# A change to a kernel

A Trainium2 kernel in Tile. Each change is traced through the code before it is run; then its result is given, and at the end why.

## The inputs

From the reference program:

~~~python
kernel_name = 'mk_gnn_preln_d1_gnn_r8_08bc4e'
_drawn_inputs = setup_inputs
def setup_inputs(seed: int=0):
    np.random.seed(seed)
    _w = jnp.asarray
    def _rec_inputs():
        import jax
        import jax.numpy as jnp
        _gk = jax.random.key(seed)
        x = -0.0003713 + 1 * jax.random.normal(jax.random.fold_in(_gk, 1), (12500, 128), jnp.float32)
        _s = jax.random.randint(jax.random.fold_in(_gk, 2), (200000,), 0, 12500, jnp.int32)
        _d = jax.random.randint(jax.random.fold_in(_gk, 3), (200000,), 0, 12500, jnp.int32)
        _loop = jnp.arange(12500, dtype=jnp.int32)
        src = jnp.concatenate([_s, _d, _loop])
        dst = jnp.concatenate([_d, _s, _loop])
        _o = jnp.argsort(dst, stable=True)
        src = src[_o]
        dst = dst[_o]
        edge_attr_48 = -4.21973e-05 + 0.999841 * jax.random.normal(jax.random.fold_in(_gk, 12), (412500, 48), jnp.float32)
        return (x, src, dst, edge_attr_48)
    x, src, dst, edge_attr_48 = _rec_inputs()
    def _L0_gnn_setup():
        import jax, jax.numpy as jnp
        import numpy as np
        N_NODES = 12500
        N_EDGES = 200000
        NODE_DIM = 128
        EDGE_DIM = 48
        GLOBAL_DIM = 64
        N_GRAPHS = 64
        HIDDEN = 256
        key = jax.random.key(seed)
        ks = jax.random.split(key, 9)
        nodes = jax.random.normal(ks[0], (N_NODES, NODE_DIM), dtype=jnp.float32)
        edges = jax.random.normal(ks[1], (N_EDGES, EDGE_DIM), dtype=jnp.float32)
        edge_index = jax.random.randint(ks[2], (2, N_EDGES), 0, N_NODES, dtype=jnp.int64)
        batch = jnp.sort(jax.random.randint(ks[3], (N_NODES,), 0, N_GRAPHS, dtype=jnp.int64))
        graph_globals = jax.random.normal(ks[4], (N_GRAPHS, GLOBAL_DIM), dtype=jnp.float32)
        in_dim = NODE_DIM + EDGE_DIM + GLOBAL_DIM
        s1 = 1.0 / np.sqrt(in_dim)
        s2 = 1.0 / np.sqrt(HIDDEN)
        W1 = jax.random.uniform(ks[5], (in_dim, HIDDEN), minval=-s1, maxval=s1, dtype=jnp.float32)
        b1 = jax.random.uniform(ks[6], (HIDDEN,), minval=-s1, maxval=s1, dtype=jnp.float32)
        W2 = jax.random.uniform(ks[7], (HIDDEN, NODE_DIM), minval=-s2, maxval=s2, dtype=jnp.float32)
        b2 = jax.random.uniform(ks[8], (NODE_DIM,), minval=-s2, maxval=s2, dtype=jnp.float32)
        return {'nodes': nodes, 'edges': edges, 'edge_index': edge_index, 'batch': batch, 'graph_globals': graph_globals, 'W1': W1, 'b1': b1, 'W2': W2, 'b2': b2}
    _L0_gnn_all = _L0_gnn_setup()
    _L0_gnn_in = {k: v for k, v in _L0_gnn_all.items() if k in ('graph_globals', 'W1', 'b1', 'W2', 'b2')}
    del _L0_gnn_all
    return {'x': x, 'src': src, 'dst': dst, 'edge_attr_48': edge_attr_48, 'L0_gnn_graph_globals': _L0_gnn_in['graph_globals'], 'L0_gnn_W1': _L0_gnn_in['W1'], 'L0_gnn_b1': _L0_gnn_in['b1'], 'L0_gnn_W2': _L0_gnn_in['W2'], 'L0_gnn_b2': _L0_gnn_in['b2']}
def setup_inputs(seed=0):
    import zlib
    import numpy as np
    out = dict(_drawn_inputs(seed))
    spreads = {}
    factors = {'L0_gnn_b1': 4.149}
    for name, (base, spread) in spreads.items():
        noise = np.random.default_rng([zlib.crc32(name.encode()), seed]).standard_normal(out[name].shape)
        drawn = base * np.exp(spread * noise) if base else spread * noise
        out[name] = jnp.asarray(drawn.astype(out[name].dtype))
    for name, factor in factors.items():
        out[name] = (out[name] * factor).astype(out[name].dtype)
    return out
~~~

## The kernel

This version passes the check below. Lines that stand in the diff are not repeated here, as marked.

~~~python
from contextlib import ExitStack
import concourse.bass as bass
import concourse.tile as tile
from concourse import mybir
from concourse.bass import ds
from concourse._compat import with_exitstack
F32 = mybir.dt.float32
I32 = mybir.dt.int32
AF = mybir.ActivationFunctionType
OP = mybir.AluOpType
AX = mybir.AxisListType
DVE = mybir.EngineType.DVE
PSUM = bass.MemoryType.PSUM
P = 128
EPS = 1e-5
@with_exitstack
def kernel_body(
    ctx: ExitStack,
    tc: tile.TileContext,
    x: bass.AP,
    dst: bass.AP,
    edge_attr: bass.AP,
    graph_globals: bass.AP,
    W1: bass.AP,
    b1: bass.AP,
    W2: bass.AP,
    b2: bass.AP,
    out: bass.AP,
):
    nc = tc.nc
    N, D = x.shape
    E, DE = edge_attr.shape
    G = graph_globals.shape[1]
    H = W1.shape[1]
    NH = H // P
    HI = 64
# ... lines 37 to 65 stand in the diff
        assert N % (4 * P) % 2 == 0 and N % (4 * P) <= 2 * P
        blocks.append((0, N % (4 * P) // 2, 2))
        n0 = N % (4 * P)
    while n0 < N:
        r = 4 if N - n0 > 4 * P else 2
# ... lines 71 to 94 stand in the diff
    w2 = const.tile([P, NH, D], F32)
    b1_sb = const.tile([P, NH], F32)
# ... lines 97 to 107 stand in the diff
        k = m - m % 16
# ... lines 109 to 211 stand in the diff
            xv = xt.rearrange("p r d -> p (r d)")[:, :r * D]
            for p0, p1 in by_rows(m):
                nc.sync.dma_start(xv[p0:p1], rows_of(x, a + p0 * r, p1 - p0, r))
            xs[j] = xt
# ... lines 216 to 222 stand in the diff
                nc.vector.bn_aggr(mv[:m, q, :], st[:m, q, :])
            scale[j] = st, mv
# ... lines 225 to 237 stand in the diff
        def plus_b2(j):
            a, m, r = blocks[j]
            xb = mp.tile([P, 4, D], F32, name="xb", bufs=4)
            nc.gpsimd.tensor_tensor(xb[:m, :r], xs[j][:m, :r], b2_sb[:m, None, :].to_broadcast([m, r, D]), OP.add)
            xbs[j] = xb
        def normal(j):
            a, m, r = blocks[j]
            xn = mp.tile([P, 4, D], F32, name="xn")
            for q in range(r):
                nc.scalar.activation(xn[:m, q], xs[j][:m, q], AF.Relu,
                                     bias=shift[j][:m, q:q + 1], scale=scale[j][:m, q:q + 1])
            ht[j] = xn
        def turn(j):
            a, m, r = blocks[j]
            pt = ps_t.tile([P, 512], F32, name="pt")
            for q in range(r):
                nc.tensor.transpose(pt[:, q * m:(q + 1) * m], ht[j][:m, q], ident[:m, :m])
            ht[j] = pt
        def keep(j):
            a, m, r = blocks[j]
            hT = mp.tile([P, 4 * P], F32, name="hT")
            nc.scalar.copy(hT[:, :m * r].rearrange("d (p r) -> d r p", r=r),
                           ht[j][:, :m * r].rearrange("d (r p) -> d r p", r=r))
            ht[j] = hT
        def bank(j, h):
            n = blocks[j][1] * blocks[j][2]
            small = n <= 256
            if h == 0 or not small:
                banks[j] = ps_h.tile([P, 512], F32, name="ph")
            return n, small, banks[j][:, 256 * h * small:256 * h * small + n]
        def first_h(j):
            for h in range(NH):
                n, small, ph = bank(j, h)
# ... lines 271 to 295 stand in the diff
            for h in range(NH):
                nc.scalar.activation(hids[j][:, h, :r, :m], hids.pop((j, h)).rearrange("h (p r) -> h r p", r=r),
# ... lines 298 to 317 stand in the diff
            nc.gpsimd.dma_start(w1a[HI:K2], W1[D:D + DE])
            nc.gpsimd.dma_start(w1u, W1[D + DE:D + DE + G])
            with nc.allow_non_contiguous_dma(reason="a few hundred numbers, once"):
                nc.gpsimd.dma_start(b1_sb, b1.rearrange("(a p) -> p a", p=P))
                nc.gpsimd.dma_start(u, graph_globals[0:1].rearrange("a g -> g a"))
# ... lines 323 to 473 stand in the diff
                           skip_runtime_bounds_check_because="clamped to 0..1 on the chip")
    with tc.If(isbad >= 1):
        WA = HI
        BA = 100
        assert N % BA == 0
        with tc.tile_pool(name="any", bufs=1) as ap, tc.tile_pool(
            name="ps_any", bufs=1, space=PSUM
        ) as pp:
            lo_row = ap.tile([1, NCH + 1], I32, name="lo_row")
            hi_row = ap.tile([1, NCH + 1], I32, name="hi_row")
            nc.gpsimd.memset(aggT, 0.0)
            def limits(df, rows, c0):
                sp = ap.tile([P, 2], F32, name="sp")
                nc.vector.tensor_reduce(sp[:rows, 0:1], df, AX.X, OP.min)
                nc.vector.tensor_reduce(sp[:rows, 1:2], df, AX.X, OP.max)
                nc.vector.tensor_scalar(sp[:rows], sp[:rows], 0.0, float(N - 1), OP.max, OP.min)
                for s, row in ((0, lo_row), (1, hi_row)):
                    pr = pp.tile([1, P], F32, name="pr")
                    nc.tensor.transpose(pr[:, :rows], sp[:rows, s:s + 1], ident[:rows, :rows])
                    nc.vector.tensor_copy(row[:, c0:c0 + rows], pr[:, :rows])
                return sp
            for c0 in range(0, NCH, P):
                rows = min(P, NCH - c0)
                di = ap.tile([P, CE], I32, name="di2")
                nc.sync.dma_start(di[:rows], dst[c0 * CE:(c0 + rows) * CE].rearrange("(c e) -> c e", e=CE))
                df = ap.tile([P, CE], F32, name="df2")
                nc.vector.tensor_copy(df[:rows], di[:rows])
                sp = limits(df[:rows], rows, c0)
                nc.vector.tensor_scalar(df[:rows], df[:rows], sp[:rows, 0:1], None, OP.subtract)
                dv = df.rearrange("c (p t) -> c t p", t=T)
                for t in range(T):
                    pt = pp.tile([P, P], F32, name="pt2")
                    nc.tensor.transpose(pt[:, :rows], dv[:rows, t, :], ident[:rows, :rows])
                    nc.scalar.copy(rel[:, c0:c0 + rows, t], pt[:, :rows])
            ta = NCH * CE
            d1 = ap.tile([1, TAIL], I32, name="d1")
            nc.sync.dma_start(d1, dst[None, ta:E])
            f1 = ap.tile([1, TAIL], F32, name="f1")
            nc.vector.tensor_copy(f1, d1)
            sp = limits(f1, 1, NCH)
            nc.vector.tensor_scalar(f1, f1, sp[0:1, 0:1], None, OP.subtract)
            for t in range(T):
                pt = pp.tile([P, P], F32, name="pt2")
                nc.tensor.transpose(pt[:TP, :1], f1.rearrange("c (p t) -> c t p", t=T)[:, t, :], ident[:1, :1])
                nc.scalar.copy(relt[:TP, t:t + 1], pt[:TP, :1])
            def windows(e, r_view, c, k):
                lo, hi = [nc.values_load(row[0:1, c], min_val=0, max_val=N - 1,
                                         skip_runtime_bounds_check_because="clamped to 0..N-1 on the chip")
                          for row in (lo_row, hi_row)]
                r = ap.tile([P, T], F32, name="r")
                nc.vector.tensor_scalar(r[:k], r_view, float(WA), None, OP.add)
                with tc.For_i(lo, hi + 1, WA) as at:
# ... lines 526 to 532 stand in the diff
                        nc.tensor.matmul(ps, e[:k, t * DE:(t + 1) * DE], oh[:k, t, :],
                                         start=(t == 0), stop=(t == T - 1))
                    to = aggT[:DE, ds(at + BEFORE, WA)]
                    nc.vector.tensor_tensor(to, to, ps, OP.add)
            with tc.For_i(0, NCH, 1) as c:
# ... lines 538 to 546 stand in the diff
                st = ap.tile([P, 6], F32, name="st2")
                mv = ap.tile([P, 2], F32, name="mv2")
                sc = ap.tile([P, 1], F32, name="sc2")
                sh = ap.tile([P, 1], F32, name="sh2")
                nc.vector.bn_stats(st[:BA], xt[:BA])
                nc.vector.bn_aggr(mv[:BA], st[:BA])
                nc.scalar.activation(sc[:BA], mv[:BA, 1:2], AF.Sqrt, bias=eps[:BA])
                nc.vector.reciprocal(sc[:BA], sc[:BA])
                nc.vector.scalar_tensor_tensor(sh[:BA], mv[:BA, 0:1], -1.0, sc[:BA], OP.mult, OP.mult)
                xn = ap.tile([P, D], F32, name="xn2")
                nc.scalar.activation(xn[:BA], xt[:BA], AF.Relu, bias=sh[:BA], scale=sc[:BA])
                pt = pp.tile([P, P], F32, name="pt2")
                nc.tensor.transpose(pt[:, :BA], xn[:BA], ident[:BA, :BA])
# ... lines 560 to 566 stand in the diff
                    nc.tensor.matmul(ph, w1h[:, h * P:(h + 1) * P], hT, start=True, stop=False)
                    nc.tensor.matmul(ph, w1a[:DE, h * P:(h + 1) * P], ag[:DE], start=False, stop=True)
                    nc.scalar.activation(hid[:, h], ph, AF.Relu, bias=bias[:, h:h + 1])
                po = pp.tile([P, D], F32, name="po2")
                for h in range(NH):
                    nc.tensor.matmul(po[:BA], hid[:, h], w2[:, h], start=(h == 0), stop=(h == NH - 1))
                ot = ap.tile([P, D], F32, name="ot2")
                nc.vector.tensor_tensor(ot[:BA], po[:BA], xt[:BA], OP.add)
                nc.vector.tensor_tensor(ot[:BA], ot[:BA], b2_sb[:BA], OP.add)
                nc.sync.dma_start(out[ds(a, BA)], ot[:BA])
_INS = ["x", "dst", "edge_attr_48", "L0_gnn_graph_globals", "L0_gnn_W1", "L0_gnn_b1", "L0_gnn_W2", "L0_gnn_b2"]
_OUTS = [((12500, 128), "float32")]
def kernel(**inputs):
    import numpy as _np
    import concourse.bacc as _bacc
    import concourse.tile as _tile
    from concourse import mybir as _mybir
    from concourse.bass_utils import run_bass_kernel_spmd as _run
    nc = _bacc.Bacc("TRN2", target_bir_lowering=False, num_devices=1)
    arrays, args = {}, []
    for name in _INS:
        a = _np.ascontiguousarray(inputs[name])
        arrays[f"in_{name}_dram"] = a
        args.append(nc.dram_tensor(f"in_{name}_dram", a.shape, _mybir.dt.from_np(a.dtype), kind="ExternalInput").ap())
    for i, (shape, dtype) in enumerate(_OUTS):
        dt = _mybir.dt.from_np(_np.dtype(dtype))
        args.append(nc.dram_tensor(f"out_{i}_dram", shape, dt, kind="ExternalOutput").ap())
    with _tile.TileContext(nc) as tc:
        kernel_body(tc, *args)
    r = _run(nc, [arrays], core_ids=[0])
    got = tuple(r.results[0][f"out_{i}_dram"] for i in range(len(_OUTS)))
    return got[0]
~~~

## The check

Each version is built for the chip and then run in the instruction-level simulator with its race detector on. The run must end, and the outputs must be finite and agree with the reference within bounds. A version can fail by a data race, a semaphore race, a deadlock, NaN or inf, wrong values, a read of memory that it has not written, or a refusal by the build. The simulator fills memory that was never written with NaN and refuses most reads of bytes that still belong to an earlier tile. Tile gives a tile its slot at its first write; tiles of one tag take their slots in the order in which the code first writes them, while other ready work may be reordered; a deadlock over slots is found when the kernel is built.

## Change 1, to the kernel above

~~~diff
--- before.py
+++ after.py
@@ -37,29 +37,31 @@
     K2 = HI + DE
     T = 6
     CE = P * T
-    CG = 3
-    GE = CG * CE
     W = 32
-    BEFORE, STEP = 40, 24
-    WG = STEP * (CG - 1) + W
+    CH = P // W
+    CS = 2 * CH
+    ES = CS * CE
+    BEFORE, SECOND, WP = 118, 102, 116
+    WG = SECOND + WP
     NCH = E // CE
-    NGF = NCH // CG
+    NSF = NCH // CS
     TAIL = E - NCH * CE
-    assert NCH % CG == 0 and TAIL % T == 0 and 0 < TAIL
+    NS = NSF + 1
+    assert NCH == NSF * CS + 1 and TAIL % T == 0 and 0 < TAIL
     TP = TAIL // T
-    NG = NGF + 1
     PER = 11
-    SPAN = GE * N * PER // E
+    SPAN = ES * N * PER // E
     EACH = -(-SPAN // PER)
-    NGP = -(-NG // PER) * PER
-    HALF = GE * N // (2 * E)
+    NSP = -(-NS // PER) * PER
+    HALF = (2 * CH + 1) * CE * N // (2 * E)
+    LAST = (2 * NCH - 1) * CE * N // (2 * E)
     SLACK = 47
-    def centre(g):
-        return SPAN * (g // PER) + EACH * (g % PER) + HALF
-    def low(g):
-        return max(0, min(N - 1, centre(g) - SLACK))
-    def high(g):
-        return max(0, min(N - 1, centre(g) + SLACK))
+    def centre(s):
+        return SPAN * (s // PER) + EACH * (s % PER) + HALF if s < NSF else LAST
+    def low(s):
+        return max(0, min(N - 1, centre(s) - SLACK))
+    def high(s):
+        return max(0, min(N - 1, centre(s) + SLACK))
     blocks = []
     n0 = 0
     if N % (4 * P):
@@ -71,24 +73,23 @@
         blocks.append((n0, P, r))
         n0 += r * P
     NBL = len(blocks)
-    NS = NG // 2
-    assert NG % 2 == 0
-    ready = [max(g for g in range(NG) if low(g) - BEFORE < a + m * r) // 2 for a, m, r in blocks]
-    parts = [(0, 30)]
+    ready = [max(s for s in range(NS) if low(s) - BEFORE < a + m * r) for a, m, r in blocks]
+    parts = [(0, 4 * CS)]
     while parts[-1][0] + parts[-1][1] < NCH:
         c0 = parts[-1][0] + parts[-1][1]
-        parts.append((c0, min(126, NCH - c0)))
+        parts.append((c0, min(P, NCH - c0)))
     const = ctx.enter_context(tc.tile_pool(name="const", bufs=1))
     rel = const.tile([P, NCH, T], F32)
     relt = const.tile([P, T], F32)
-    aggT = const.tile([DE, N + BEFORE + HI], F32)
-    at_i = const.tile([1, NGP], I32)
+    aggT = const.tile([HI + DE, N + WG], F32)
+    at_i = const.tile([1, NSP], I32)
     bad = const.tile([1, 1], I32)
     ident = const.tile([P, P], F32)
-    iota = const.tile([P, HI], F32)
-    ones = const.tile([P, 1], F32)
+    iota = const.tile([P, P], F32)
+    ones = const.tile([P, P], F32)
     eps = const.tile([P, 1], F32)
     over = const.tile([P, 1], F32)
+    overp = const.tile([P, 1], F32)
     w1h = const.tile([D, H], F32)
     w1a = const.tile([P, H], F32)
     w1u = const.tile([G, H], F32)
@@ -97,11 +98,11 @@
     u = const.tile([G, 1], F32)
     b2_sb = const.tile([P, D], F32)
     bias = const.tile([P, NH], F32)
-    def load_edges(e, c0, n):
+    def load_edges(e, c, n):
         nc.sync.dma_start(
-            e[:, :n], edge_attr[c0 * CE:(c0 + n) * CE].rearrange("(c p t) d -> p c (t d)", p=P, t=T))
+            e[:, :n], edge_attr[c * CE:(c + n) * CE].rearrange("(c p t) d -> p c (t d)", p=P, t=T))
     def load_tail(e):
-        nc.sync.dma_start(e[:TP, 0], edge_attr[NCH * CE:E].rearrange("(p t) d -> p (t d)", t=T))
+        nc.sync.dma_start(e[:TP], edge_attr[NCH * CE:E].rearrange("(p t) d -> p (t d)", t=T))
     def rows_of(ap, a, m, r):
         return ap[a:a + m * r].rearrange("(p r) d -> p (r d)", r=r)
     def by_rows(m):
@@ -109,103 +110,167 @@
         return [(0, k)] + ([(k, m)] if k < m else [])
     fast = ExitStack()
     with fast:
-        ep = fast.enter_context(tc.tile_pool(name="edges", bufs=14))
-        ohp = fast.enter_context(tc.tile_pool(name="oh", bufs=4))
+        ep = fast.enter_context(tc.tile_pool(name="edges", bufs=22))
+        ohp = fast.enter_context(tc.tile_pool(name="oh", bufs=3))
         dp = fast.enter_context(tc.tile_pool(name="dst", bufs=2))
         xp = fast.enter_context(tc.tile_pool(name="x", bufs=4))
         mp = fast.enter_context(tc.tile_pool(name="mlp", bufs=2))
-        ps_agg = fast.enter_context(tc.tile_pool(name="ps_agg", bufs=1, space=PSUM))
+        ps_agg = fast.enter_context(tc.tile_pool(name="ps_agg", bufs=2, space=PSUM))
+        ps_p = fast.enter_context(tc.tile_pool(name="ps_p", bufs=2, space=PSUM))
         ps_t = fast.enter_context(tc.tile_pool(name="ps_t", bufs=1, space=PSUM))
         ps_h = fast.enter_context(tc.tile_pool(name="ps_h", bufs=2, space=PSUM))
         ps_o = fast.enter_context(tc.tile_pool(name="ps_o", bufs=1, space=PSUM))
         one = fast.enter_context(tc.tile_pool(name="once", bufs=1))
-        NACC = 4
-        acc = [ps_agg.tile([P, 512], F32, name=f"ps{i}") for i in range(NACC)]
-        NCK = 2 * len(parts) + 2
+        NCK = 4 * len(parts) + 2
         chk = one.tile([P, NCK + 1], F32)
-        offrow = one.tile([1, 126], F32)
-        off = one.tile([126, 1], F32)
-        mids = one.tile([1, NGP], I32)
-        cen = one.tile([1, NGP], F32)
-        dev = one.tile([1, NGP], F32)
-        devc = one.tile([1, NGP], F32)
-        edges, onehots, xs, scale, shift, xbs, ht, hids, pos, outs = ({} for _ in range(10))
-        banks, dsts, reps = {}, {}, {}
+        cen = one.tile([1, NSP], F32)
+        dev = one.tile([1, NSP], F32)
+        devc = one.tile([1, NSP], F32)
+        pos = one.tile([P, NS, 2], F32)
+        wcol = one.tile([P, 2], F32)
+        wi = one.tile([P, 1], I32)
+        perm = one.tile([P, CH, P // CH], F32)
+        quarter = one.tile([P, CH], F32)
+        same_c = one.tile([P, CH, W], F32)
+        same_h = one.tile([P, P // CH], F32)
+        NSB = 3
+        sums = [one.tile([P, 2, P], F32, name=f"sums{i}") for i in range(NSB)]
+        edges, onehots, places, banks_s, banks_p = ({} for _ in range(5))
+        xs, scale, shift, xbs, ht, hids, pos_o, outs, banks, dsts = ({} for _ in range(10))
         def load_dst(i):
             c0, rows = parts[i]
-            di = dp.tile([126, CE], I32, name="di")
-            md = dp.tile([126, 1], I32, name="md")
-            with nc.allow_non_contiguous_dma(reason="one number a row"):
-                nc.sync.dma_start(
-                    md[:rows],
-                    dst[c0 * CE:(c0 + rows) * CE].rearrange("(g e) -> g e", e=GE)[:, GE // 2:GE // 2 + 1]
-                    .to_broadcast([rows // CG, CG]))
+            di = dp.tile([P, CE], I32, name="di")
             nc.sync.dma_start(di[:rows], dst[c0 * CE:(c0 + rows) * CE].rearrange("(c e) -> c e", e=CE))
-            dsts[i] = di, md
+            dsts[i] = di
         def shift_dst(i):
             c0, rows = parts[i]
-            di, md = dsts[i]
-            sub = dp.tile([126, 1], F32, name="sub")
-            nc.vector.tensor_tensor(sub[:rows], md[:rows], off[:rows], OP.add)
-            df = dp.tile([126, CE], F32, name="df")
+            di = dsts[i]
+            sub = dp.tile([P, 1], F32, name="sub")
+            mid = dp.tile([P, 1], F32, name="mid")
+            nc.vector.tensor_scalar(sub[:rows], di[:rows, CE // 2:CE // 2 + 1], float(-W // 2), None, OP.add)
+            df = dp.tile([P, CE], F32, name="df")
             nc.vector.tensor_scalar(df[:rows], di[:rows], sub[:rows], None, OP.subtract)
-            dsts[i] = df
+            nc.vector.tensor_scalar(mid[:rows], sub[:rows], float(W // 2), None, OP.add)
+            dsts[i] = df, mid
+        def middles(i):
+            c0, rows = parts[i]
+            n = rows // CS
+            s0 = c0 // CS
+            mid = dsts[i][1]
+            a = dp.tile([P, P // CH], F32, name="own")
+            nc.vector.tensor_scalar(a[:rows, :2 * n], same_h[:rows, :2 * n], mid[:rows], None, OP.mult)
+            b = dp.tile([P, P // CS, 2], F32, name="ref")
+            nc.vector.tensor_scalar(
+                b[:rows, :n], perm[:rows, 0].rearrange("k (s h) -> k s h", h=2)[:, :n, 1:2].to_broadcast([rows, n, 2]),
+                mid[:rows], -1.0, OP.mult, OP.mult)
+            pt = ps_t.tile([P, 512], F32, name="pt")
+            nc.tensor.matmul(pt[:, :2 * n], same_c[:rows].rearrange("k c w -> k (c w)"), a[:rows, :2 * n],
+                             start=True, stop=False, skip_group_check=True)
+            nc.tensor.matmul(pt[:, :2 * n], ones[:rows], b[:rows, :n].rearrange("k s h -> k (s h)"),
+                             start=False, stop=True, skip_group_check=True)
+            row = P
+            nc.tensor.matmul(pt[0:1, row:row + n], mid[:rows],
+                             perm[:rows, 0].rearrange("k (s h) -> k s h", h=2)[:, :n, 1], start=False, stop=True,
+                             skip_group_check=True)
+            m = n
+            if i == len(parts) - 1:
+                nc.tensor.matmul(pt[0:1, row + n:row + n + 1], mid[:rows], perm[:rows, 0, 2 * n:2 * n + 1],
+                                 start=False, stop=True, skip_group_check=True)
+                m = n + 1
+            nc.vector.tensor_tensor(pos[:, s0:s0 + n], pt[:, :2 * n].rearrange("p (s h) -> p s h", h=2),
+                                    wcol[:, None, :].to_broadcast([P, n, 2]), OP.add)
+            r = slice(s0, s0 + m)
+            mf = dp.tile([1, P], F32, name="mf")
+            nc.vector.tensor_tensor(dev[:, r], pt[0:1, row:row + m], cen[:, r], OP.subtract)
+            nc.vector.tensor_scalar(devc[:, r], dev[:, r], float(-SLACK), float(SLACK), OP.max, OP.min)
+            nc.vector.tensor_tensor(mf[:, :m], devc[:, r], cen[:, r], OP.add)
+            nc.vector.tensor_scalar(at_i[:, r], mf[:, :m], 0.0, float(N - 1), OP.max, OP.min)
         def spread_dst(i, h):
             c0, rows = parts[i]
-            dv = dsts[i].rearrange("c (p t) -> c t p", t=T)
-            pt = ps_t.tile([P, 512], F32, name="pt")
+            dv = dsts[i][0].rearrange("c (p t) -> c t p", t=T)
+            pool, name = (ps_o, "po") if h and not i else (ps_t, "pt")
+            pt = pool.tile([P, 512], F32, name=name)
             for t in range(3):
                 nc.tensor.transpose(pt[:, t * rows:(t + 1) * rows], dv[:rows, 3 * h + t, :], ident[:rows, :rows])
             nc.scalar.copy(
                 rel[:, c0:c0 + rows, 3 * h:3 * h + 3].rearrange("p c t -> p t c"),
                 pt[:, :3 * rows].rearrange("p (t c) -> p t c", t=3))
-        def outside(v, n, m, col):
+        def outside(v, n, m, col, most=over):
             sc = mp.tile([P, CE], F32, name="sc")
             nc.scalar.activation(sc[:n, :m], v, AF.Relu, scale=-1.0, accum_out=chk[:n, col:col + 1])
-            nc.scalar.activation(sc[:n, :m], v, AF.Relu, bias=over[:n], accum_out=chk[:n, col + 1:col + 2])
+            nc.scalar.activation(sc[:n, :m], v, AF.Relu, bias=most[:n], accum_out=chk[:n, col + 1:col + 2])
         def check_dst(i):
-            rows = parts[i][1]
-            outside(dsts[i][:rows], rows, CE, 2 * i)
-        def load(g):
-            e = ep.tile([P, CG, T * DE], F32, name="e")
-            if g < NGF:
-                load_edges(e, g * CG, CG)
+            c0, rows = parts[i]
+            outside(dsts[i][0][:rows], rows, CE, 4 * i)
+            n, s0 = rows // CS, c0 // CS
+            outside(pos[:, s0:s0 + n].rearrange("p s h -> p (s h)"), P, 2 * n, 4 * i + 2, overp)
+        def load(s):
+            es = []
+            for c in range(0, CS if s < NSF else 2, 2):
+                e = ep.tile([P, 2, T * DE], F32, name="e")
+                if s < NSF:
+                    load_edges(e, s * CS + c, 2)
+                else:
+                    load_edges(e, s * CS, 1)
+                    load_tail(e[:, 1])
+                es += [e[:, 0], e[:, 1]]
+            edges[s] = es
+        def onehot(s):
+            oh = ohp.tile([P, CS * T, W], F32, name="oh")
+            def compare(k, a, b, r):
+                nc.vector.tensor_tensor(
+                    oh[:k, a:b], iota[:k, None, :W].to_broadcast([k, b - a, W]),
+                    r[:, :, None].to_broadcast([k, b - a, W]), OP.is_equal)
+            def chunks(a, b):
+                compare(P, a * T, b * T, rel[:, s * CS + a:s * CS + b, :].rearrange("p c t -> p (c t)"))
+            if s == NSF:
+                chunks(0, 1)
+                compare(TP, T, 2 * T, relt[:TP])
+            elif s < 2:
+                chunks(0, CH)
+                chunks(CH, CS)
             else:
-                load_tail(e)
-            edges[g] = e
-        def onehot(s):
-            oh = ohp.tile([P, 2, CG * T, W], F32, name="oh")
-            n = 2 * CG if 2 * s + 1 < NGF else CG
-            def compare(to, k, m, r):
-                nc.vector.tensor_tensor(
-                    to, iota[:k, None, :W].to_broadcast([k, m, W]), r[:, :, None].to_broadcast([k, m, W]), OP.is_equal)
-            compare(oh.rearrange("p g n w -> p (g n) w")[:, :n * T], P, n * T,
-                    rel[:, 2 * s * CG:2 * s * CG + n, :].rearrange("p c t -> p (c t)"))
-            if n == CG:
-                compare(oh[:TP, 1, :T], TP, T, relt[:TP])
+                chunks(0, CS)
             onehots[s] = oh
         def aggregate(s):
-            es, oh, ps = (edges.pop(2 * s), edges.pop(2 * s + 1)), onehots.pop(s), acc[s % NACC]
-            for i in range(CG * T):
-                c, t = i // T, i % T
-                for h in range(2):
-                    if 2 * s + h < NGF:
-                        k, at, last = P, STEP * c, CG * T
-                    else:
-                        k, at, last = TP, STEP, T
-                    if i < last:
+            es, oh = edges.pop(s), onehots.pop(s)
+            ps = ps_agg.tile([P, 512], F32, name="ps")[:, :2 * DE].rearrange("p (h f) -> p h f", h=2)
+            banks_s[s] = ps
+            whole = s < NSF
+            for h in range(2) if whole else (1,):
+                for t in range(T):
+                    for q in range(CH) if whole else range(2):
+                        c = CH * h + q if whole else q
+                        k = P if whole or not q else TP
                         nc.tensor.matmul(
-                            ps[HI * h:HI * h + DE, at:at + W], es[h][:k, c, t * DE:(t + 1) * DE], oh[:k, h, i, :],
-                            start=(i == 0), stop=(i == last - 1), skip_group_check=True)
+                            ps[W * q:W * (q + 1), h], oh[:k, c * T + t], es[c][:k, t * DE:(t + 1) * DE],
+                            start=(t == 0 and (h == 0 or not whole)), stop=(t == T - 1), skip_group_check=True)
+        def keep_sums(s):
+            h = slice(0, 2) if s < NSF else slice(1, 2)
+            k = P if s < NSF else 2 * W
+            to = sums[s % NSB].rearrange("p h (u f) -> p h u f", u=2)[:k, h, :, :DE]
+            ps = banks_s.pop(s)
+            nc.scalar.copy(to, ps[:k, h, None, :].to_broadcast([k, h.stop - h.start, 2, DE]))
+        def place_columns(s):
+            po = ohp.tile([P, 2, WP], F32, name="place")
+            nc.vector.tensor_tensor(po, iota[:, None, :WP].to_broadcast([P, 2, WP]),
+                                    pos[:, s, :, None].to_broadcast([P, 2, WP]), OP.is_equal)
+            places[s] = po
+        def place(s):
+            banks_p[s] = pp = ps_p.tile([P, 512], F32, name="pp")
+            po = places.pop(s)
+            whole = s < NSF
+            k = P if whole else 2 * W
+            for h in range(2) if whole else (1,):
+                nc.tensor.matmul(pp[:HI + DE, SECOND * h:SECOND * h + WP], sums[s % NSB][:k, h, :HI + DE], po[:k, h],
+                                 start=(h == 0 or not whole), stop=(h == 1), skip_group_check=True)
         def add(s):
-            for h in range(2):
-                g = 2 * s + h
-                _, v = nc.values_load_multi_w_load_instructions(
-                    at_i[0:1, g:g + 1], engines=[DVE], min_val=low(g), max_val=high(g),
-                    skip_runtime_bounds_check_because="clamped to these on the chip")
-                a, w = (0, WG) if g < NGF else (STEP, W)
-                to = aggT[:DE, ds(v[0] + a, w)]
-                nc.vector.tensor_tensor(to, to, acc[s % NACC][HI * h:HI * h + DE, a:a + w], OP.add)
+            _, v = nc.values_load_multi_w_load_instructions(
+                at_i[0:1, s:s + 1], engines=[DVE], min_val=low(s), max_val=high(s),
+                skip_runtime_bounds_check_because="clamped to these on the chip")
+            a = 0 if s < NSF else SECOND
+            to = aggT[:, ds(v[0] + a, WG - a)]
+            nc.vector.tensor_tensor(to, to, banks_p.pop(s)[:HI + DE, a:WG], OP.add)
         def load_x(j):
             a, m, r = blocks[j]
             xt = xp.tile([P, 4, D], F32, name="xt")
@@ -216,7 +281,7 @@
         def stats(j):
             a, m, r = blocks[j]
             st = mp.tile([P, 4, 6], F32, name="st")
-            mv = mp.tile([P, 4, 2], F32, name="mv")
+            mv = mp.tile([P, 4, 2], F32, name="mv", bufs=3)
             for q in range(r):
                 nc.vector.bn_stats(st[:m, q, :], xs[j][:m, q, :])
             for q in range(r):
@@ -225,13 +290,13 @@
         def root(j):
             a, m, r = blocks[j]
             st, mv = scale[j]
-            sc = mp.tile([P, 4], F32, name="sc4")
+            sc = mp.tile([P, 4], F32, name="sc4", bufs=3)
             nc.scalar.activation(sc[:m, :r], mv[:m, :r, 1], AF.Sqrt, bias=eps[:m])
             scale[j] = sc, mv
         def factors(j):
             a, m, r = blocks[j]
             sc, mv = scale[j]
-            sh = mp.tile([P, 4], F32, name="sh4")
+            sh = mp.tile([P, 4], F32, name="sh4", bufs=3)
             nc.vector.reciprocal(sc[:m, :r], sc[:m, :r])
             nc.vector.scalar_tensor_tensor(sh[:m, :r], mv[:m, :r, 0], -1.0, sc[:m, :r], OP.mult, OP.mult)
             scale[j], shift[j] = sc, sh
@@ -271,25 +336,16 @@
                 nc.tensor.matmul(ph, w1h[:, h * P:(h + 1) * P], ht[j][:, :n], start=(h == 0 or not small),
                                  stop=False, skip_group_check=True)
                 hids[j, h] = ph
-        def repeat(j):
-            a, m, r = blocks[j]
-            rp = mp.tile([P, 4 * P], F32, name="rp")
-            nc.scalar.copy(rp[HI:K2, :m * r], aggT[:DE, BEFORE + a:BEFORE + a + m * r])
-            reps[j] = rp
         def first_a(j):
             a, m, r = blocks[j]
             n = m * r
-            two = j in reps
             for q in range(0, n, 256):
                 w = min(256, n - q)
                 for h in range(NH):
-                    if h and two:
-                        nc.tensor.matmul(hids[j, h][:, q:q + w], w1a[HI:K2, h * P:(h + 1) * P], reps[j][HI:K2, q:q + w],
-                                         start=False, stop=True, skip_group_check=True)
-                    else:
-                        c = BEFORE + a + q
-                        nc.tensor.matmul(hids[j, h][:, q:q + w], w1a[:DE, h * P:(h + 1) * P], aggT[:DE, c:c + w],
-                                         start=False, stop=True, skip_group_check=True)
+                    c = BEFORE + a + q
+                    k = slice(HI * h, HI * h + DE)
+                    nc.tensor.matmul(hids[j, h][:, q:q + w], w1a[k, h * P:(h + 1) * P], aggT[k, c:c + w],
+                                     start=False, stop=True, skip_group_check=True)
         def relu(j):
             a, m, r = blocks[j]
             hids[j] = mp.tile([P, NH, 4, P], F32, name="hid")
@@ -298,20 +354,20 @@
                                      AF.Relu, bias=bias[:, h:h + 1])
         def second(j):
             a, m, r = blocks[j]
-            pos[j] = ps_o.tile([P, 4, D], F32, name="po")
+            pos_o[j] = ps_o.tile([P, 512], F32, name="po").rearrange("p (r d) -> p r d", r=4)
             for q in range(r):
                 for h in range(NH):
-                    nc.tensor.matmul(pos[j][:m, q], hids[j][:, h, q, :m], w2[:, h], start=(h == 0), stop=(h == NH - 1))
+                    nc.tensor.matmul(pos_o[j][:m, q], hids[j][:, h, q, :m], w2[:, h], start=(h == 0), stop=(h == NH - 1))
         def result(j):
             a, m, r = blocks[j]
             ot = mp.tile([P, 4, D], F32, name="ot", bufs=3)
-            nc.vector.tensor_tensor(ot[:m, :r], pos[j][:m, :r], xbs[j][:m, :r], OP.add)
+            nc.vector.tensor_tensor(ot[:m, :r], pos_o[j][:m, :r], xbs[j][:m, :r], OP.add)
             outs[j] = ot
         def store(j):
             a, m, r = blocks[j]
             ov = outs[j].rearrange("p r d -> p (r d)")[:, :r * D]
             for p0, p1 in by_rows(m):
-                nc.sync.dma_start(rows_of(out, a + p0 * r, p1 - p0, r), ov[p0:p1])
+                nc.gpsimd.dma_start(rows_of(out, a + p0 * r, p1 - p0, r), ov[p0:p1])
         def load_weights():
             nc.gpsimd.dma_start(w1h, W1[0:D])
             nc.gpsimd.dma_start(w1a[0:DE], W1[D:D + DE])
@@ -323,151 +379,149 @@
             nc.gpsimd.dma_start(w2, W2.rearrange("(a p) d -> p a d", p=P))
             nc.gpsimd.dma_start(b2_sb, b2[None, :].to_broadcast([P, D]))
         def bias_of_globals():
-            pb = ps_o.tile([P, 4, D], F32, name="po")
-            pv = pb.rearrange("p r d -> p (r d)")
+            pv = ps_o.tile([P, 512], F32, name="po")
             for h in range(NH):
                 nc.tensor.matmul(pv[:, h:h + 1], w1u[:, h * P:(h + 1) * P], u, start=True, stop=True)
             nc.vector.tensor_tensor(bias, pv[:, :NH], b1_sb, OP.add)
-        def places():
-            mf = one.tile([1, NGP], F32)
-            nc.vector.tensor_copy(mf, mids)
-            nc.vector.tensor_tensor(dev, mf, cen, OP.subtract)
-            nc.vector.tensor_scalar(devc, dev, float(-SLACK), float(SLACK), OP.max, OP.min)
-            nc.vector.tensor_tensor(mf, devc, cen, OP.add)
-            nc.vector.tensor_scalar(at_i, mf, 0.0, float(N - 1), OP.max, OP.min)
         def deviation():
             nc.vector.tensor_tensor(dev, dev, devc, OP.subtract)
             nc.vector.tensor_tensor(devc, dev, dev, OP.mult)
-            nc.vector.tensor_reduce(chk[0:1, NCK:NCK + 1], devc[:, :NG], AX.X, OP.max)
+            nc.vector.tensor_reduce(chk[0:1, NCK:NCK + 1], devc[:, :NS], AX.X, OP.max)
         def tail_dst():
             di = one.tile([P, T], I32)
             md = one.tile([P, 1], I32)
             ta = NCH * CE
+            at = ta - CE // 2
             with nc.allow_non_contiguous_dma(reason="84 numbers, once"):
                 nc.sync.dma_start(di[:TP], dst[ta:E].rearrange("(p t) -> p t", t=T))
-                nc.sync.dma_start(md[:TP], dst[None, ta + TAIL // 2:ta + TAIL // 2 + 1].to_broadcast([TP, 1]))
+                nc.sync.dma_start(md[:TP], dst[None, at:at + 1].to_broadcast([TP, 1]))
             sub = one.tile([P, 1], F32)
-            nc.vector.tensor_scalar(sub[:TP], md[:TP], float(STEP - BEFORE), None, OP.add)
+            nc.vector.tensor_scalar(sub[:TP], md[:TP], float(-W // 4), None, OP.add)
             nc.vector.tensor_scalar(relt[:TP], di[:TP], sub[:TP], None, OP.subtract)
-            outside(relt[:TP], TP, T, 2 * len(parts))
+            outside(relt[:TP], TP, T, 4 * len(parts))
+            nc.vector.tensor_copy(pos[:, NSF], wcol[:, 1:2].to_broadcast([P, 2]))
+            nc.vector.tensor_scalar(pos[W:2 * W, NSF], pos[W:2 * W, NSF], float(W // 4), None, OP.add)
         def verdict():
             worst = one.tile([P, 1], F32)
             nc.vector.tensor_reduce(worst, chk, AX.X, OP.max)
-            pw = ps_o.tile([P, 4, D], F32, name="po")
-            pv = pw.rearrange("p r d -> p (r d)")
-            nc.tensor.matmul(pv[0:1, :1], worst, ones, start=True, stop=True)
+            pv = ps_t.tile([P, 512], F32, name="pt")
+            nc.tensor.matmul(pv[0:1, :1], worst, ones[:, 0:1], start=True, stop=True)
             nc.vector.tensor_scalar(bad, pv[0:1, :1], 0.0, 1.0, OP.max, OP.min)
-        AHEAD = 10
+        AHEAD = 5
         EARLY = 2
+        LAG = 2
         with tc.manual_schedule():
             load_dst(0)
-            nc.gpsimd.memset(mids, 0)
-            with nc.allow_non_contiguous_dma(reason="a number a group, once"):
-                nc.scalar.dma_start(
-                    mids[:, :NGF],
-                    dst[:NGF * GE].rearrange("(a g e) -> a g e", a=1, e=GE)[:, :, GE // 2])
-                nc.scalar.dma_start(
-                    mids[:, NGF:NG], dst[None, NCH * CE + TAIL // 2:NCH * CE + TAIL // 2 + 1])
-            nc.gpsimd.iota(offrow, pattern=[[0, 42], [STEP, CG]], base=-BEFORE, channel_multiplier=0,
-                           allow_small_or_imprecise_dtypes=True)
-            nc.gpsimd.memset(ones, 1.0)
-            nc.gpsimd.memset(ident, 0.0)
+            nc.vector.memset(ident, 0.0)
+            nc.vector.memset(perm, 0.0)
+            nc.vector.memset(ones, 1.0)
             nc.gpsimd.affine_select(out=ident, in_=ident, compare_op=OP.not_equal, fill=1.0, base=0,
                                     pattern=[[-1, P]], channel_multiplier=1)
-            nc.gpsimd.iota(iota, pattern=[[1, HI]], base=0, channel_multiplier=0,
+            nc.gpsimd.iota(iota, pattern=[[1, P]], base=0, channel_multiplier=0,
                            allow_small_or_imprecise_dtypes=True)
-            nc.gpsimd.iota(cen, pattern=[[SPAN, NGP // PER], [EACH, PER]], base=HALF, channel_multiplier=0,
+            nc.gpsimd.affine_select(out=perm, in_=perm, compare_op=OP.not_equal, fill=1.0, base=0,
+                                    pattern=[[-1, CH], [-CH, P // CH]], channel_multiplier=1)
+            nc.gpsimd.iota(wi, pattern=[[0, 1]], base=0, channel_multiplier=1)
+            nc.gpsimd.iota(cen, pattern=[[SPAN, NSP // PER], [EACH, PER]], base=HALF, channel_multiplier=0,
                            allow_small_or_imprecise_dtypes=True)
+            nc.gpsimd.memset(cen[:, NSF:NS], float(LAST))
             ZN = 16
             zw = -(-aggT.shape[1] // ZN)
             def zero(i):
                 nc.gpsimd.memset(aggT[:, i * zw:min((i + 1) * zw, aggT.shape[1])], 0.0)
             zero(0)
-            nc.gpsimd.memset(eps, EPS)
-            nc.gpsimd.memset(over, float(1 - W))
-            nc.gpsimd.memset(chk, 0.0)
+            nc.vector.memset(eps, EPS)
+            nc.vector.memset(over, float(1 - W))
+            nc.vector.memset(overp, float(1 - WP))
+            nc.vector.memset(chk, 0.0)
+            for t in sums:
+                nc.vector.memset(t, 0.0)
             warm = one.tile([P, 1], F32)
             nc.scalar.activation(warm, eps, AF.Sqrt, bias=eps)
-            for ps in acc:
-                nc.vector.memset(ps[:, :WG], 0.0)
-            po = ps_o.tile([P, 4, D], F32, name="po")
-            pv = po.rearrange("p r d -> p (r d)")
-            nc.tensor.matmul(pv[:126, :1], offrow, ones[0:1], start=True, stop=True)
-            nc.vector.tensor_copy(off, pv[:126, :1])
-            for g in range(2):
-                load(g)
             shift_dst(0)
             spread_dst(0, 0)
             spread_dst(0, 1)
+            load(0)
             load_x(0)
+            load(1)
             load_dst(1)
-            for g in range(2, AHEAD):
-                load(g)
+            load(2)
+            load_x(1)
+            for s in range(3, AHEAD):
+                load(s)
             onehot(0)
-            places()
-            for g in range(1, EARLY):
-                onehot(g)
+            nc.vector.tensor_reduce(quarter, perm, AX.X, OP.add)
+            nc.vector.tensor_copy(same_c, quarter[:, :, None].to_broadcast([P, CH, W]))
+            nc.vector.tensor_reduce(same_h, perm.rearrange("k c a -> k a c"), AX.X, OP.add)
+            nc.vector.tensor_single_scalar(wi, wi, W - 1, OP.bitwise_and)
+            nc.vector.tensor_scalar(wcol[:, 0:1], wi, float(SECOND), None, OP.add)
+            nc.vector.tensor_copy(wcol[:, 1:2], wi)
+            onehot(1)
             load_weights()
-            check_dst(0)
             todo = {}
-            def at_step(g, f, *a):
-                todo.setdefault(g, []).append((f, a))
-            start = [r + 2 for r in ready]
-            start[0] += 2
-            at_step(start[0] - 1, bias_of_globals)
-            at_step(2, deviation)
+            def at(s, f, *a):
+                todo.setdefault(s, []).append((f, a))
+            start = [r + LAG + 1 for r in ready]
+            start[0] += 1
+            at(start[0] - 1, bias_of_globals)
+            at(1, middles, 0)
+            at(1, check_dst, 0)
             for i in range(1, len(parts)):
-                need = parts[i][0] // (2 * CG)
-                s0 = max(1, need - 7)
+                need = parts[i][0] // CS
+                s0 = max(1, need - 5)
                 if i > 1:
-                    at_step(max(1, need - 15), load_dst, i)
-                at_step(s0, shift_dst, i)
-                at_step(s0 + 1, spread_dst, i, 0)
-                at_step(s0 + 1, spread_dst, i, 1)
-                at_step(s0 + 2, check_dst, i)
-            at_step(NS - 20, tail_dst)
-            at_step(NS - 10, verdict)
+                    at(max(1, need - 9), load_dst, i)
+                at(s0, shift_dst, i)
+                at(s0, spread_dst, i, 0)
+                at(s0 + 1, spread_dst, i, 1)
+                at(s0 + 2, middles, i)
+                at(s0 + 3, check_dst, i)
+            at(NS - 4, deviation)
+            at(NS - 20, tail_dst)
+            at(NS - 3, verdict)
             for i in range(1, ZN):
-                at_step(max(1, (11 * i - 10) // 2), zero, i)
+                at(max(0, min(s for s in range(NS) if high(s) + WG > i * zw) - 2), zero, i)
             for j in range(NBL):
                 s = start[j]
                 last = NBL - j if j >= NBL - 2 else 0
-                n = max(0, s - 8) if not last else start[NBL - 3] - 5 + last % 2
-                if j:
-                    at_step(max(0, n - 4), load_x, j)
-                at_step(n, stats, j)
-                at_step(n + 1, root, j)
-                at_step(n + 1, factors, j)
-                at_step(n + 2, normal, j)
-                at_step(n + 2, plus_b2, j)
+                if last:
+                    s = start[NBL - 3] + 3 - last
+                if j > 1:
+                    at(s - 9, load_x, j)
+                at(s - (4 if j < 2 else 5), stats, j)
+                at(s - (3 if j < 2 else 4), root, j)
+                at(s - 3, factors, j)
+                at(s - 2, normal, j)
+                at(s - 3, plus_b2, j)
                 if not last:
-                    at_step(s - 1, turn, j)
-                    at_step(s - 1, keep, j)
-                    if blocks[j][2] == 4:
-                        at_step(s, repeat, j)
-                    at_step(s, first_h, j)
-                    at_step(s, first_a, j)
-                    at_step(s, relu, j)
-                    at_step(s + 1, second, j)
-                    at_step(s + 2, result, j)
-                    at_step(s + 3, store, j)
-            x1, x2 = NBL - 2, NBL - 1
-            for g, f, j in ((NS - 3, turn, x1), (NS - 3, keep, x1), (NS - 1, turn, x2), (NS - 1, keep, x2),
-                            (NS - 1, first_h, x1), (NS - 1, first_h, x2),
-                            (NS, first_a, x1), (NS, relu, x1), (NS + 1, first_a, x2), (NS + 1, relu, x2),
-                            (NS + 1, second, x1), (NS + 1, result, x1), (NS + 1, store, x1),
-                            (NS + 1, second, x2), (NS + 1, result, x2), (NS + 1, store, x2)):
-                at_step(g, f, j)
+                    at(s - 1, turn, j)
+                    at(s - 1, keep, j)
+                    at(s, first_h, j)
+                    at(s, first_a, j)
+                    at(s, relu, j)
+                    at(s + 1, second, j)
+                    at(s + 2, result, j)
+                    at(s + 2, store, j)
+            x1, x2, h = NBL - 2, NBL - 1, NS + LAG
+            for s, f, j in ((h - 3, turn, x1), (h - 3, keep, x1), (h - 3, turn, x2), (h - 3, keep, x2),
+                            (h - 2, first_h, x1), (h - 2, first_h, x2),
+                            (h - 1, first_a, x1), (h - 1, relu, x1), (h, first_a, x2), (h, relu, x2),
+                            (h, second, x1), (h, result, x1), (h, store, x1),
+                            (h, second, x2), (h, result, x2), (h, store, x2)):
+                at(s, f, j)
             for s in range(max(todo) + 1):
-                for g in (2 * s + AHEAD, 2 * s + AHEAD + 1):
-                    if g < NG:
-                        load(g)
+                if 0 <= s - LAG < NS:
+                    place(s - LAG)
+                    add(s - LAG)
+                if AHEAD <= s + AHEAD - 1 < NS:
+                    load(s + AHEAD - 1)
                 for f, a in todo.get(s, []):
                     f(*a)
                 if s < NS:
                     aggregate(s)
+                    keep_sums(s)
                 if 0 < s <= NS:
-                    add(s - 1)
+                    place_columns(s - 1)
                 if s + EARLY < NS:
                     onehot(s + EARLY)
     isbad = nc.values_load(bad[0:1, 0:1], min_val=0, max_val=1,
@@ -526,7 +580,7 @@
                     at = nc.s_assert_within(at, 0, N - 1, skip_runtime_bounds_check_because="at most hi")
                     nc.vector.tensor_scalar(r[:k], r[:k], float(-WA), None, OP.add)
                     oh = ap.tile([P, T, WA], F32, name="oh2")
-                    nc.vector.tensor_tensor(oh[:k], iota[:k, None, :].to_broadcast([k, T, WA]),
+                    nc.vector.tensor_tensor(oh[:k], iota[:k, None, :WA].to_broadcast([k, T, WA]),
                                             r[:k, :, None].to_broadcast([k, T, WA]), OP.is_equal)
                     ps = pp.tile([DE, WA], F32, name="ps2")
                     for t in range(T):
@@ -538,9 +592,9 @@
                 e = ap.tile([P, T * DE], F32, name="e2")
                 nc.sync.dma_start(e, edge_attr[ds(c * CE, CE)].rearrange("(p t) d -> p (t d)", t=T))
                 windows(e, rel[:, ds(c, 1), :].rearrange("p c t -> p (c t)"), ds(c, 1), P)
-            e = ap.tile([P, 1, T * DE], F32, name="e3")
+            e = ap.tile([P, T * DE], F32, name="e3")
             load_tail(e)
-            windows(e[:, 0], relt[:TP], slice(NCH, NCH + 1), TP)
+            windows(e, relt[:TP], slice(NCH, NCH + 1), TP)
             with tc.For_i(0, N, BA) as a:
                 xt = ap.tile([P, D], F32, name="xt2")
                 nc.sync.dma_start(xt[:BA], x[ds(a, BA)])
@@ -560,7 +614,7 @@
                 hT = ap.tile([P, BA], F32, name="hT2")
                 nc.scalar.copy(hT, pt[:, :BA])
                 ag = ap.tile([P, BA], F32, name="ag2")
-                nc.vector.tensor_copy(ag[:DE], aggT[:, ds(a + BEFORE, BA)])
+                nc.vector.tensor_copy(ag[:DE], aggT[:DE, ds(a + BEFORE, BA)])
                 hid = ap.tile([P, NH, BA], F32, name="hid2")
                 for h in range(NH):
                     ph = pp.tile([P, BA], F32, name="ph2")
~~~

### Trace

1. Hunks in order.
 - Constants: BEFORE=118, SECOND=102, WP=116, WG=218, supergroups of 8 chunks, new `centre`, NS, NSP.
 - `ready` and `parts`; `aggT` grows to 112 rows by N+WG; `iota` and `ones` widen; `overp` is new.
 - Loads: `load_edges` and `load_tail`.
 - Pools: edges 22, oh 3, `ps_agg` 2, new `ps_p` 2. `mids`, `off` and `acc` go; `pos`, `perm`, `same_c`, `same_h`, `wcol` and `sums` arrive.
 - `middles` replaces `places`. `aggregate` is turned round; `keep_sums`, `place_columns` and `place` are new; `add` uses 112 rows.
 - MLP: more buffers, `repeat` gone, `po` reshaped, stores on gpsimd.
 - `tail_dst`, `verdict`, setup and step schedule; the slow path gets slices of `iota` and `aggT`.

2. Numbers. E=412500, CE=768, NCH=537, TAIL=84, TP=14, CS=8, NSF=67 (67*8+1=537), NS=68. SPAN=2048, EACH=187, NSP=77, HALF=104, LAST=12485. `parts` = (0,32), (32,128), (160,128), (288,128), (416,121), five in all, so NCK=22.

3. Space. PSUM: 2+2+1+2+1 = 8 banks, which fits. SBUF bytes, rounded up to 32: const 70496; edges 22*2304=50688; oh 18432+2784=21216; dst 2*6976=13952; x 8192; mlp 37344; once about 6080. The sum is 207968, against about 208 KiB. It fits with about 4,900 left.

4. Does the position algebra hold? `perm[k,c,a]` is 1 where k=4a+c. The first matmul gives mid of chunk 4*(half)+p//32; the second subtracts mid of chunk 8s+4. `pos` adds p%32, plus 102 for half 0. A node mid-16+w belongs at column node-ref+118 = mid-ref+w+102, which matches half 0, and also half 1 after its shift of 102. Half 0 spans about 9 to 110, inside 116; half 1 spans 0 to 101. Closed.

5. Do the PSUM flags keep the sums? In `aggregate`, start=True at t=0, h=0 clears each quadrant q; h=1 finds clear bits and overwrites. The Trainium skill's PSUM page gives this rule per bank and quadrant. In `place`, h=0 writes 0..115 and h=1 writes 102..217 without start: the overlap adds, the rest overwrites. In `middles`, columns 128 onward are disjoint from 0..31. For the tail, q=0 and q=1 are separate quadrants, each with a start. All closed.

6. Slots in program order. Edges: load(s+4) precedes aggregate(s), so 5*4=20 of 22. oh: three suffice. ps_h: the last two blocks are r=2 (at N-n0=512 the test `> 4*P` fails), n=256, one bank each, so both `first_h` calls at step 68 fit. x: block 25 loads at 60 and needs block 21's slot; normal(21) is also at 60 but is appended earlier. `po`: second(j+1) comes at start+3 or later, after result(j) at start+2, except for the last pair: result(24) and second(25) are both at step 70, where result(24) is appended earlier. No cycle found.

7. Order of producers. onehot(4) is issued at step 2 after spreads at 1 and 2; middles(1) at 3 precedes place_columns(4) at 5. Part 4: spreads at 47 and 48, middles at 49, place_columns(52) at 53. `zero(i)` runs two steps before the index of the first super reaching it, whose `add` is two steps after that index. The highest `add` end is 12499+218=12717, inside 12718. Closed.

8. Who writes rows 48..63 of the sums? `nc.vector.memset(t, 0.0)` covers all of each `sums` tile, and `keep_sums` writes columns 0..47 and 64..111. `place` reads 0..111, all written. For s=67, 64 partitions are used, with both quadrants written; `pos[:, NSF]` is written by `tail_dst` at step 48. The tail offset w+8 agrees with sub=mid-8.

9. Who writes `dev` and `devc`? Both are `one.tile([1, NSP])`, 77 columns. The removed `places()` computed them over their whole width, from `mids` that `nc.gpsimd.memset(mids, 0)` had filled; both are gone. Now `middles` writes only `dev[:, r]` and `devc[:, r]` with r = slice(s0, s0+m): 0..3, 4..19, 20..35, 36..51, and for the last part n=15, m=16, 52..67. Columns 68..76 are written by nothing printed; the iota fills only `cen`.

10. Does anything read those columns? `deviation` at step 64 runs `nc.vector.tensor_tensor(dev, dev, devc, OP.subtract)` with no slice, so it reads all 77 columns of both. It then runs `nc.vector.tensor_tensor(devc, dev, dev, OP.mult)`, again over 77. Nine columns of never-written memory, NaN by the check's rule, enter the subtraction. The reduction takes only `devc[:, :NS]`, so `chk`, `bad` and the outputs would stay clean, but the read itself still happens, on every schedule.

11. Remaining places. `at_i` beyond 67 is not read by `add`. `chk` is memset whole, and the tail columns are 20 and 21. `first_a` uses rows 64..111 of both `w1a` and `aggT`, loaded and accumulated. `ag` now slices `aggT[:DE]`, and `iota` is cut to WA=64. No further fault found.

12. Weighing: data flow, banks and slots hold. The certain fault is the full-width read in `deviation` of nine columns that lost their writer with `places`. It should be reported as a read of unwritten memory; less likely it would be named as a NaN on the way, or tolerated because the values are discarded.

Verdict before the run: it reads memory that it has not written, or goes out of bounds (chance of passing: 14 in 100).

### Result

The version failed with a data race.

~~~text
PsumBankConflict: PSUM bank conflict (core 0): PE WRITE(ph_684) and the earlier PE WRITE(ph_684) both use PSUM bank 5, partitions 0-31, and nothing orders them: the earlier instruction is PE instruction #273 and engine PE is only synchronized with PE instructions through #220. PSUM collision: two Tensor Engine matmuls from different row tiles (stationary operands at SBUF partitions 0 and 64, tiling mode 64x128) write the same PSUM bank quadrant (partitions 0-127 and 0-127) without ordering. The PE array runs different row tiles of one tiling mode concurrently; on trn2 this is NRT error 1004 (PSUM_COLLISION) at 4 or more fp32 columns per matmul and silently wrong sums at 1-2 columns.
Prior Instruction I-687 :  PE Matmult wait:S[DMASW1_49]>=16 out=[dt.float32@ph_684_set:[[512, 128], [1, 212]]] in=[dt.float32@aggT_60_set+118:[[12718, 48], [1, 212]], dt.float32@w1a_70_set:[[256, 48], [1, 128]]] start_tensor_calc=False stop_tensor_calc=True tile_size=(64, 128) tile_position=(0, 0)  update:S[PE_49]++1
Current Instruction I-688 :  PE Matmult wait:S[DMASW2_49]>=16 out=[dt.float32@ph_684_set+256:[[512, 128], [1, 212]]] in=[dt.float32@aggT_60_set+814070:[[12718, 48], [1, 212]], dt.float32@w1a_70_set+16512:[[256, 48], [1, 128]]] start_tensor_calc=False stop_tensor_calc=True tile_size=(64, 128) tile_position=(64, 0)  update:S[PE_49]++1
~~~

## Trying a fix

Two TensorE writes hit bank 5: I-687 reads rows 0-47, I-688 rows 64-111, into ph_684 at columns 0 and 256, 212 wide. Block 0 has m=106, r=2, so n=212, and `bank` puts both halves in one tile. `first_a` now takes `k = slice(HI * h, HI * h + DE)` for every block. The removed `two` confined the second row tile to r=4 blocks, whose halves have separate banks. Queue order does not separate row tiles. A repair has to keep one row tile per shared bank: blocks with n <= 256, the last two (n=256) included, must use rows 0-47 for both halves. Both row copies hold the same sums and weights, so large blocks keep their row tiles. The separate full-width read in `deviation` (steps 9 and 10) is limited to NS columns as well.

~~~diff
--- before.py
+++ after.py
@@ -344,5 +344,6 @@
                 for h in range(NH):
                     c = BEFORE + a + q
-                    k = slice(HI * h, HI * h + DE)
+                    lo = HI * h * (n > 256)
+                    k = slice(lo, lo + DE)
                     nc.tensor.matmul(hids[j, h][:, q:q + w], w1a[k, h * P:(h + 1) * P], aggT[k, c:c + w],
                                      start=False, stop=True, skip_group_check=True)
@@ -385,6 +386,6 @@
             nc.vector.tensor_tensor(bias, pv[:, :NH], b1_sb, OP.add)
         def deviation():
-            nc.vector.tensor_tensor(dev, dev, devc, OP.subtract)
-            nc.vector.tensor_tensor(devc, dev, dev, OP.mult)
+            nc.vector.tensor_tensor(dev[:, :NS], dev[:, :NS], devc[:, :NS], OP.subtract)
+            nc.vector.tensor_tensor(devc[:, :NS], dev[:, :NS], dev[:, :NS], OP.mult)
             nc.vector.tensor_reduce(chk[0:1, NCK:NCK + 1], devc[:, :NS], AX.X, OP.max)
         def tail_dst():
~~~

Small blocks now write their bank from row position 0 only, while r=4 blocks use two positions in two banks. A reused bank changes the row position of its `first_a` matmuls only after its ScalarE read. `middles` fills all 68 columns that `deviation` now reads. No buffer or byte is added. The remaining risk is a fault later in the run that the early stop just after PE instruction #273 hid, such as an unordered access around the tail matmuls; the printed flow shows none. Chance of passing: 77 in 100.

The patched version passed the check.

The patched version passed, which confirms that row position 0 for both halves of a narrow block ends the collision; it was not run on a chip. The patch cures the fault, adds no wait and keeps the second row tile for r=4 blocks. It gives up only the second row position in narrow blocks. The text before the run said that narrow blocks must use rows 0-47 for both halves; that is stricter than the rule. Rows 64-111 for both halves, a bank for each half where the pool has one free, or a synchronised order between the two writes would also meet it. The hunk in `deviation` was not run alone, so whether the check needed it is not proven.

## Why change 1 failed

The rule comes from the message and from the Trainium skill's PSUM page: two TensorE writes from different row tiles of one tiling mode may not meet in one bank and quadrant unless they are synchronised. Queue order does not prevent it, and disjoint columns do not help. Before the change `repeat` ran only for `blocks[j][2] == 4`, so narrow blocks used `w1a[:DE]` for both halves. A chip would be harmed: the page measured error 1004 at 4 or more columns.

The trace in hindsight. Step 11 touched the place: "`first_a` uses rows 64..111 of both `w1a` and `aggT`, loaded and accumulated." It checked who wrote the operands, not where the output lands. Step 6 had already noted "one bank each" for the last two blocks, and step 5 tested only flags, leaving `first_a` out. Joining `256 * h * small` in `bank` with `HI * h` in `first_a`, and asking why the removed `two = j in reps` excluded narrow blocks, would have shown the conflict. So "No further fault found" in step 11 and "data flow, banks and slots hold" in step 12 were false: the banks did not hold for the narrow blocks.

Steps 9 and 10 named a different fault, and the code supports that reading. The first run stopped earlier and the patched version no longer has the read, so how the check treats it was never run. Step 12 ranked it first although `deviation` comes at step 64, long after block 0's `first_a`; even if certain, it would not be met first.

To carry over. When a change moves a matmul's contraction rows to another start partition, list for every block size which other matmuls write the same PSUM bank and quadrant, and check that those of one tiling mode share a row tile or have a synchronised order.
